# A change to a kernel

A Trainium2 kernel in Tile for eight cores. Each change is traced through the code before it is run; then its result is given, and at the end why.

## The inputs

From the reference program:

~~~python
kernel_name = 'mk_perceiver_d1_seqx_r4_b7184f'
~~~

The reference program's inputs, by name, type and shape, before any split over the cores:

~~~text
x: bfloat16 [1, 256, 256]
ctx_768: bfloat16 [1, 4096, 192]
L0_xattn_Wq: bfloat16 [256, 1024]
L0_xattn_Wk: bfloat16 [192, 1024]
L0_xattn_Wv: bfloat16 [192, 1024]
L0_xattn_Wo: bfloat16 [1024, 256]
L0_xattn_bo: bfloat16 [256]
L0_attn_w_attn: bfloat16 [256, 288]
L0_attn_w_proj: bfloat16 [256, 256]
L0_ffn_router_w: bfloat16 [256, 8]
L0_ffn_router_b: bfloat16 [8]
L0_ffn_routed_w1: bfloat16 [8, 256, 128]
L0_ffn_routed_w3: bfloat16 [8, 256, 128]
L0_ffn_routed_w2: bfloat16 [8, 128, 256]
L0_ffn_shared_w1: bfloat16 [2, 256, 128]
L0_ffn_shared_w3: bfloat16 [2, 256, 128]
L0_ffn_shared_w2: bfloat16 [2, 128, 256]
~~~

## The kernel

This version passes the check below.

~~~python
import concourse.bass as bass
from concourse import mybir
BF = mybir.dt.bfloat16
F32 = mybir.dt.float32
I32 = mybir.dt.int32
ACTF = mybir.ActivationFunctionType
ALU = mybir.AluOpType
AX = mybir.AxisListType
E = mybir.EngineType
NCORES = 8
T = 256
TOK = T // NCORES
EPS = 1e-5
NEG = -1e30
L_LO, L_HI = 1e-20, 1e20
def input_shard_spec():
    heads = (None, ("core_a", "core_b", "hbm"))
    return {"L0_xattn_Wq": heads, "L0_xattn_Wk": heads, "L0_xattn_Wv": heads}
def kernel(tc, ins, outs):
    nc = tc.nc
    x, ctx, out = ins["x"], ins["ctx_768"], outs[0]
    Wq, Wk, Wv = ins["L0_xattn_Wq"], ins["L0_xattn_Wk"], ins["L0_xattn_Wv"]
    Wo, bo = ins["L0_xattn_Wo"], ins["L0_xattn_bo"]
    Wa, Wp = ins["L0_attn_w_attn"], ins["L0_attn_w_proj"]
    RW, RB = ins["L0_ffn_router_w"], ins["L0_ffn_router_b"]
    groups = [list(range(NCORES))]
    with tc.manual_schedule(engines={E.PE, E.DVE, E.Activation, E.Pool, E.SP}), tc.sbuf_pool(name="const", bufs=1) as cp:
        def sb(shape, dt, name):
            return cp.tile(shape, dt, name=name)
        zz = sb([128, 512], BF, "zz")
        nc.vector.memset(zz[:], 0.0)
        xT = sb([128, 2, 256], BF, "xT")
        xt = sb([128, 2, 256], BF, "xt")
        nc.sync.dma_start(out=xt[:], in_=x[0].rearrange("(t p) c -> p t c", p=128))
        def pieces(eng, w, name):
            t = sb([128, 3, 128], BF, name)
            for h in range(2):
                eng.dma_start(out=t[64 * h:64 * h + 64], in_=w[:, :].rearrange("(j p) n -> p j n", p=64))
            return t
        wk3 = pieces(nc.gpsimd, Wk, "wk3")
        wq = sb([128, 2, 128], BF, "wq")
        nc.gpsimd.dma_start(out=wq[:], in_=Wq.rearrange("(c p) n -> p c n", p=128))
        nc.scalar.preload_act_table_set("natural_log_exp_and_others")
        ctxT = sb([128, 5, 2048], BF, "ctxT")
        pairs = ctx[0].rearrange("(n two) c -> n (two c)", two=2)
        def load_ctx(windows, lo, hi):
            c = 64 * windows.start
            nc.sync.dma_start_transpose(ctxT[:, windows, lo:hi], pairs[lo:hi, c:c + 128 * len(range(windows.start, windows.stop, 2))])
        for lo in (0, 512, 1024, 1536):
            load_ctx(slice(0, 5, 2), lo, lo + 512)
            load_ctx(slice(1, 4, 2), lo, lo + 512)
        nc.sync.dma_start_transpose(xT[:], x[0])
        ident = sb([128, 128], BF, "ident")
        nc.gpsimd.memset(ident[:], 0.0)
        nc.gpsimd.affine_select(out=ident[:], in_=ident[:], pattern=[[-1, 128]], base=0, channel_multiplier=1,
                                compare_op=ALU.not_equal, fill=1.0)
        wv3 = pieces(nc.gpsimd, Wv, "wv3")
        maskf = sb([128, 2, 256], BF, "maskf")
        nc.gpsimd.memset(maskf[:], 0.0)
        nc.gpsimd.affine_select(out=maskf[:], in_=maskf[:], pattern=[[-128, 2], [1, 256]], base=0, channel_multiplier=-1,
                                compare_op=ALU.is_ge, fill=NEG)
        ones = sb([128, 128], BF, "ones")
        nc.vector.memset(ones[:], 1.0 / 256)
        coff = sb([128, 128], BF, "coff")
        nc.vector.memset(coff[:], -1.0 / 256)
        cdiag = sb([128, 128], BF, "cdiag")
        nc.gpsimd.tensor_tensor(out=cdiag[:], in0=ident[:], in1=ones[:], op=ALU.subtract)
        epsc = sb([128, 1], F32, "epsc")
        nc.vector.memset(epsc[:], EPS)
        vaug = sb([128, 8, 2, 2, 2, 65], BF, "vaug")
        nc.vector.memset(vaug[:].rearrange("p u e t h d -> p (u e t h) d")[:, :, 64:65], 1.0)
        v2aug = sb([128, 2, 17], BF, "v2aug")
        nc.vector.memset(v2aug[:], 1.0)
        halfi = sb([TOK, TOK], BF, "halfi")
        nc.gpsimd.tensor_scalar(out=halfi[:], in0=ident[0:TOK, 0:TOK], scalar1=0.5, scalar2=None, op0=ALU.mult)
        one1 = sb([128, 128], BF, "one1")
        nc.vector.memset(one1[:], 1.0)
        hm = sb([128, 8, TOK], BF, "hm")
        nc.gpsimd.memset(hm[:], 1.0)
        nc.gpsimd.affine_select(out=hm[:], in_=hm[:], pattern=[[-16, 8], [0, TOK]], base=0, channel_multiplier=1,
                                compare_op=ALU.is_ge, fill=0.0)
        nc.gpsimd.affine_select(out=hm[:], in_=hm[:], pattern=[[16, 8], [0, TOK]], base=15, channel_multiplier=-1,
                                compare_op=ALU.is_ge, fill=0.0)
        cmove = sb([128, 2, 2, 128], BF, "cmove")
        nc.gpsimd.memset(cmove[:], -1.0 / 256)
        for c in range(2):
            for m in range(2):
                nc.gpsimd.affine_select(out=cmove[:, c, m], in_=cmove[:, c, m], pattern=[[-2, 128]], base=128 * c - m,
                                        channel_multiplier=1, compare_op=ALU.not_equal, fill=1.0 - 1.0 / 256)
        bob = sb([128, 2], BF, "bob")
        nc.sync.dma_start(out=bob[:], in_=bo.rearrange("(p m) -> p m", m=2))
        bor = sb([1, 256], BF, "bor")
        nc.sync.dma_start(out=bor[:], in_=bo.rearrange("(o n) -> o n", o=1))
        wo = sb([128, 8, 256], BF, "wo")
        nc.gpsimd.dma_start(out=wo[:], in_=Wo.rearrange("(r p) n -> p r n", p=128))
        wa = sb([128, 2, 288], BF, "wa")
        nc.sync.dma_start(out=wa[:], in_=Wa.rearrange("(p c) n -> p c n", c=2))
        wp = sb([64, 4, 256], BF, "wp")
        for g in range(4):
            nc.sync.dma_start(out=wp[g * 16:(g + 1) * 16, :, :], in_=Wp[g * 64:(g + 1) * 64, :].rearrange("(h d) n -> d h n", d=16))
        rwb = sb([128, 2, 8], BF, "rwb")
        nc.sync.dma_start(out=rwb[:], in_=RW.rearrange("(p c) e -> p c e", c=2))
        rbb = sb([TOK, 8], BF, "rbb")
        nc.sync.dma_start(out=rbb[:], in_=RB.rearrange("(o e) -> o e", o=1).to_broadcast([TOK, 8]))
        w1 = sb([128, 10, 2, 128], BF, "w1")
        w3 = sb([128, 10, 2, 128], BF, "w3")
        w2 = sb([128, 10, 256], BF, "w2")
        for wt, n in ((w1, "w1"), (w3, "w3")):
            for lo, hi, kind in ((0, 8, "routed"), (8, 10, "shared")):
                nc.sync.dma_start(out=wt[:, lo:hi].rearrange("p e c h -> p e (c h)"),
                                  in_=ins["L0_ffn_%s_%s" % (kind, n)].rearrange("e (p c) h -> p e (c h)", c=2))
        nc.sync.dma_start(out=w2[:, 0:8, :], in_=ins["L0_ffn_routed_w2"].rearrange("e p n -> p e n"))
        nc.sync.dma_start(out=w2[:, 8:10, :], in_=ins["L0_ffn_shared_w2"].rearrange("e p n -> p e n"))
        kT = sb([128, 2, 2048], BF, "kT")
        qT = sb([128, 256], BF, "qT")
        oT = sb([128, 256], BF, "oT")
        oall = sb([128, 8, TOK], BF, "oall")
        x1b = sb([128, 2, TOK], BF, "x1b")
        xall = sb([128, 2, 8, TOK], BF, "xall")
        ob = sb([TOK, 256], BF, "ob")
        oball = sb([TOK, 8, 256], BF, "oball")
        okc = sb([TOK, 2], BF, "okc")
        okall = sb([TOK, 8, 2], BF, "okall")
        okm = sb([1, 1], F32, "okm")
        redo = sb([1, 1], I32, "redo")
        masko = sb([128, 2, TOK], BF, "masko")
        xo = sb([128, 2, TOK], BF, "xo")
        woc = sb([128, 8, 256], BF, "woc")
        wpc = sb([64, 4, 256], BF, "wpc")
        wkr = sb([128, 2, 8, 16], BF, "wkr")
        rwf = sb([128, 2, 8], F32, "rwf")
        rbf = sb([TOK, 8], F32, "rbf")
        def centre(w, wc, p, k, name):
            t = sb([p, k, 128], F32, "rowsum" + name)
            nc.gpsimd.tensor_tensor(out=t[:], in0=w[:, :, 0:128], in1=w[:, :, 128:256], op=ALU.add)
            n = 64
            while n:
                nc.gpsimd.tensor_tensor(out=t[:, :, 0:n], in0=t[:, :, 0:n], in1=t[:, :, n:2 * n], op=ALU.add)
                n //= 2
            nc.gpsimd.tensor_scalar(out=t[:, :, 1], in0=t[:, :, 0], scalar1=-1.0 / 256, scalar2=None, op0=ALU.mult)
            nc.gpsimd.tensor_tensor(out=wc[:], in0=w[:], in1=t[:, :, 1:2].to_broadcast([p, k, 256]), op=ALU.add)
        def prepare():
            centre(wo, woc, 128, 8, "o")
            pid = nc.gpsimd.partition_id()
            nc.gpsimd.tensor_copy(masko[:], maskf[:, :, bass.ds(pid * TOK, TOK)])
            nc.gpsimd.tensor_copy(xo[:], xT[:, :, bass.ds(pid * TOK, TOK)])
            nc.gpsimd.tensor_scalar(out=wkr[:], in0=wa[:, :, 256:272].unsqueeze(2).to_broadcast([128, 2, 8, 16]), scalar1=0.25,
                                    scalar2=None, op0=ALU.mult)
            nc.gpsimd.tensor_copy(rwf[:], rwb[:])
            nc.gpsimd.tensor_copy(rbf[:], rbb[:])
        BANK = 2048
        def bank(pool, shape, b, name, dt=F32):
            return pool.tile(shape, dt, name=name, offset=b * BANK)
        def rsqrt(dst, src):
            nc.scalar.activation(dst, src, ACTF.Ln, bias=epsc[:])
            nc.scalar.activation(dst, dst, ACTF.Exp, scale=-0.5)
        on = sb([128, 2, 2, 64], BF, "on")
        rl = sb([128, 2, 2], F32, "rl")
        def normalise(av, rl, name):
            nc.vector.reciprocal(rl[:], av[:, :, :, 64])
            for qt in range(2):
                nc.vector.tensor_tensor(out=on[:, qt], in0=av[:, :, qt, 0:64],
                                        in1=rl[:, :, qt].unsqueeze(2).to_broadcast([128, 2, 64]), op=ALU.mult)
        def transpose_out(pool, b):
            otp = bank(pool, [128, 256], b, "otp%d" % b, BF)
            for qt in range(2):
                nc.tensor.transpose(otp[:, qt * 128:(qt + 1) * 128], on[:, qt].rearrange("p a d -> p (a d)"), ident[:])
            nc.vector.tensor_copy(oT[:], otp[:])
        def count_bad(dst, rl, shape, name):
            ge = sb(shape, F32, name + "g")
            nc.vector.tensor_scalar(out=ge[:], in0=rl, scalar1=L_LO, scalar2=None, op0=ALU.is_ge)
            le = sb(shape, F32, name + "e")
            nc.vector.tensor_scalar(out=le[:], in0=rl, scalar1=L_HI, scalar2=None, op0=ALU.is_le)
            nc.vector.tensor_tensor(out=ge[:], in0=ge[:], in1=le[:], op=ALU.mult)
            nc.vector.tensor_reduce(out=dst, in_=ge[:], axis=AX.X, op=ALU.min)
        ok = sb([128, 2], BF, "ok")
        def cross_fast(pa):
            with tc.sbuf_pool(name="wrk", bufs=10) as wk:
                def pair(n):
                    return [bank(pa, [128, 512], 2 + i, "%s%d" % (n, i)) for i in range(2)]
                st0, st1 = pair("st")
                spare = bank(pa, [128, 512], 1, "spare")
                def warm(n, t=spare):
                    for _ in range(n):
                        nc.tensor.matmul(t[:], zz[:, 0:128], zz[:], start=True, stop=True)
                warm(8)
                st6 = sb([128, 2, 6], F32, "st6")
                mv = sb([128, 2, 2], F32, "mv")
                for t in range(2):
                    nc.vector.bn_stats(out=st6[:, t], in_=xt[:, t])
                for t in range(2):
                    nc.vector.bn_aggr(out=mv[:, t], in_=st6[:, t])
                rstd = sb([128, 2], F32, "rstd")
                rsqrt(rstd[:], mv[:, :, 1])
                xn = sb([128, 2, 256], BF, "xn")
                xnT = sb([128, 2, 256], BF, "xnT")
                xps = [bank(pa, [128, 256], 4 + 2 * c, "xps%d" % c, BF) for c in range(2)]
                for t in range(2):
                    nc.vector.tensor_scalar(out=xn[:, t], in0=xt[:, t], scalar1=mv[:, t, 0:1], scalar2=rstd[:, t:t + 1],
                                            op0=ALU.subtract, op1=ALU.mult)
                    for c in range(2):
                        nc.tensor.transpose(xps[c][:, t * 128:(t + 1) * 128], xn[:, t, c * 128:(c + 1) * 128], ident[:])
                nc.vector.tensor_copy(xnT[:, 0], xps[0][:])
                nc.scalar.copy(xnT[:, 1], xps[1][:])
                kv = {}
                def half(banks, n):
                    return [bank(pa, [128, 256], int(b), "%s%d" % (n, i)) for i, b in enumerate(banks)]
                def project_k(u, banks):
                    ps = kv["k", u] = half(banks, "k%d" % u)
                    for j in range(3):
                        for eo in range(2):
                            r = slice(64 * eo, 64 * eo + 64)
                            nc.tensor.matmul(ps[eo][:], wk3[r, j, :], ctxT[r, 2 * eo + j, u * 256:(u + 1) * 256],
                                             start=(j == 0), stop=(j == 2), skip_group_check=True)
                    for eo in range(2):
                        dst = kT[:, eo, u * 256:(u + 1) * 256]
                        (nc.scalar.copy if u == 0 and eo else nc.vector.tensor_copy)(dst, ps[eo][:])
                def project_v(u, banks):
                    ps = kv["v", u] = half(banks, "v%d" % u)
                    for t in range(2):
                        for j in range(3):
                            for eo in range(2):
                                r = slice(64 * eo, 64 * eo + 64)
                                n = u * 256 + 128 * t
                                nc.tensor.matmul(ps[eo][:, 128 * t:128 + 128 * t], ctxT[r, 2 * eo + j, n:n + 128], wv3[r, j, :],
                                                 start=(t == 0 and j == 0), stop=(j == 2 and t == 1), skip_group_check=True)
                    dst = vaug[:, u].rearrange("p e t h d -> p e (t h) d")[:, :, :, 0:64]
                    for eo in range(2):
                        nc.vector.tensor_copy(dst[:, eo], ps[eo][:].rearrange("p (b d) -> p b d", d=64))
                sc, P = {}, {}
                def scores(k):
                    sc[k] = bank(pa, [128, 2, 2, 256], 4 + 2 * (k % 2), "sc%d" % k)
                    for eo in range(2):
                        for h in range(2):
                            r = slice(64 * h, 64 * h + 64)
                            nc.tensor.matmul(sc[k][:, h, eo], kT[r, eo, k * 128:(k + 1) * 128], qT[r, :], start=True, stop=True, skip_group_check=True)
                    P[k] = wk.tile([128, 2, 2, 256], BF, name="P")
                    nc.scalar.activation(P[k][:], sc[k][:], ACTF.Exp, scale=0.125)
                def attend(k):
                    for eo in range(2):
                        for h in range(2):
                            for qt in range(2):
                                i = (eo * 2 + h) * 2 + qt
                                nc.tensor.matmul(avv[:, h, qt], P[k][:, h, eo, qt * 128:(qt + 1) * 128], vaug[:, k // 2, eo, k % 2, h, :],
                                                 start=(k == 0 and i == 0), stop=(k == 15 and i == 7), skip_group_check=True)
                for c in range(2):
                    nc.tensor.matmul(st1[:, 0:256], wq[:, c, :], xnT[:, c, :], start=(c == 0), stop=(c == 1))
                nc.scalar.copy(qT[:], st1[:, 0:256])
                prepare()
                avv = None
                order = """k0:01 s0 k1:23 s1 v0:01 s2 k2:01 s3 v1:23 s4 k3:01 s5 v2:23 s6 k4:01 s7 a0 a1 s8 k5:20 a2 s9 v3:12 a3 s10 k6:01 a4
                    s11 v4:20 a5 s12 k7:12 a6 s13 v5:01 a7 s14 v6:20 a8 a9 s15 v7:12 a10 a11 a12 a13 a14 a15"""
                for o in order.split():
                    i, _, banks = o[1:].partition(":")
                    if o == "a0":
                        avv = bank(pa, [128, 512], 3, "av")[:, 0:260].rearrange("p (h q d) -> p h q d", h=2, q=2)
                    if banks:
                        (project_k if o[0] == "k" else project_v)(int(i), banks)
                    else:
                        (scores if o[0] == "s" else attend)(int(i))
                normalise(avv, rl, "f")
                transpose_out(pa, 2)
                state = pre(pa, "f")
                return state
        def cross_exact(xa):
            with tc.sbuf_pool(name="xw", bufs=2) as xw:
                dg = sb([128, 2, 2, 128], BF, "dgx")
                for h in range(2):
                    r = slice(64 * h, 64 * h + 64)
                    for qt in range(2):
                        mp = sb([128, 8], F32, "mp%d%d" % (h, qt))
                        for i in range(8):
                            s = bank(xa, [128, 512], i % 2, "xs%d%d%d" % (h, qt, i))
                            nc.tensor.matmul(s[:], qT[r, qt * 128:(qt + 1) * 128], kT[r, i // 4, (i % 4) * 512:(i % 4) * 512 + 512],
                                             start=True, stop=True)
                            nc.vector.tensor_reduce(out=mp[:, i:i + 1], in_=s[:], axis=AX.X, op=ALU.max)
                        nm = sb([128, 1], F32, "nm%d%d" % (h, qt))
                        nc.vector.tensor_reduce(out=nm[:], in_=mp[:], axis=AX.X, op=ALU.max)
                        nc.vector.tensor_scalar(out=dg[:, h, qt], in0=ident[:], scalar1=nm[:], scalar2=-1.0, op0=ALU.mult, op1=ALU.mult)
                avx = bank(xa, [128, 512], 2, "avx")
                avv = avx[:, 0:260].rearrange("p (h q d) -> p h q d", h=2, q=2)
                for k in range(16):
                    sc = bank(xa, [128, 2, 2, 256], 4, "xsc%d" % k)
                    for h in range(2):
                        r = slice(64 * h, 64 * h + 64)
                        for eo in range(2):
                            nc.tensor.matmul(sc[:, h, eo], one1[:], dg[:, h].rearrange("p q n -> p (q n)"),
                                             start=(eo == 0), stop=False, skip_group_check=True)
                        for eo in range(2):
                            nc.tensor.matmul(sc[:, h, eo], kT[r, eo, k * 128:(k + 1) * 128], qT[r, :], start=False, stop=True, skip_group_check=True)
                    P = xw.tile([128, 2, 2, 256], BF, name="xP")
                    nc.scalar.activation(P[:], sc[:], ACTF.Exp, scale=0.125)
                    for eo in range(2):
                        for h in range(2):
                            for qt in range(2):
                                i = (eo * 2 + h) * 2 + qt
                                nc.tensor.matmul(avv[:, h, qt], P[:, h, eo, qt * 128:(qt + 1) * 128], vaug[:, k // 2, eo, k % 2, h, :],
                                                 start=(k == 0 and i == 0), stop=(k == 15 and i == 7), skip_group_check=True)
                normalise(avv, rl, "x")
                transpose_out(xa, 0)
                return pre(xa, "x")
        def pre(pb, nm_):
            s2 = [bank(pb, [128, 512], 4 + kc, "s2%d%s" % (kc, nm_)) for kc in range(2)]
            X = bank(pb, [128, 2, TOK], 6, "X" + nm_)
            O = bank(pb, [TOK, 256], 7, "O" + nm_)
            for kc in range(2):
                nc.tensor.matmul(s2[kc][:], ident[:], masko[:, kc:kc + 1, :].to_broadcast([128, 16, TOK]), start=True, stop=False, skip_group_check=True)
            for m in range(2):
                for c in range(2):
                    nc.tensor.matmul(X[:, m], cmove[:, c, m], xo[:, c, :], start=(m == 0 and c == 0), stop=False, skip_group_check=True)
                    nc.tensor.matmul(X[:, m], (cdiag if c == m else coff)[:], bob[:, c:c + 1].to_broadcast([128, TOK]),
                                     start=False, stop=False, skip_group_check=True)
            for c in range(2):
                nc.tensor.matmul(O[:, c * 128:(c + 1) * 128], xo[:, c, :], ident[:], start=(c == 0), stop=False, skip_group_check=True)
            nc.tensor.matmul(O[:], one1[0:1, 0:TOK], bor[:], start=False, stop=False, skip_group_check=True)
            return s2, X, O
        def rest(cc, pb, exact, state):
            nm_ = "x" if exact else "f"
            s2, X, O = state
            def st(shape, dt, name):
                return sb(shape, dt, name + nm_)
            banks = {"a": 3, "b": 2, "c": 0, "d": 1}
            used = []
            def ps(shape, tag, dt=F32):
                used.append(tag)
                return bank(pb, shape, banks[tag], "t%d%s" % (len(used), nm_), dt)
            def warm(n, tag):
                D = ps([128, 512], tag)
                for _ in range(n):
                    nc.tensor.matmul(D[:], zz[:, 0:128], zz[:], start=True, stop=True)
            def residual(lo, hi):
                for r in range(lo, hi):
                    nc.tensor.matmul(O[:], oall[:, r, :], wo[:, r, :], start=False, stop=False, skip_group_check=True)
            if True:
                cc.remote_dma_broadcast_einops(oall[:], oT[:].rearrange("p (s c) -> p s c", s=8), remote_sem=cc.sems[0],
                                               rearrange="R p S c -> S p R c")
                warm(1, "d")
                if not exact:
                    count_bad(ok[:, 0:1], rl[:].rearrange("p h q -> p (h q)"), [128, 4], "cb")
                cc.wait_inc(cc.sems[0], 16, acquire=[oall[:]])
                for r in range(8):
                    for m in range(2):
                        nc.tensor.matmul(X[:, m], woc[:, r, m:256:2], oall[:, r, :], start=False, stop=(r == 7), skip_group_check=True)
                nc.vector.tensor_copy(x1b[:], X[:])
                cc.remote_dma_broadcast_einops(xall[:], x1b[:], remote_sem=cc.sems[1], repeat="R p b c -> S p b R c")
                if not exact:
                    centre(wp, wpc, 64, 4, "p")
                warm(1, "d")
                sq1 = st([128, 2, TOK], BF, "sq1")
                nc.vector.tensor_tensor(out=sq1[:], in0=x1b[:], in1=x1b[:], op=ALU.mult)
                qp = ps([128, 2, TOK], "a")
                for m in range(2):
                    for c in range(2):
                        nc.tensor.matmul(qp[:, m], wa[:, c, m * 128:(m + 1) * 128], x1b[:, c, :], start=(m == 0 and c == 0), stop=(c == 1), skip_group_check=True)
                v1 = ps([128, TOK], "b")
                for c in range(2):
                    nc.tensor.matmul(v1[:], ones[:], sq1[:, c, :], start=(c == 0), stop=(c == 1))
                rs1 = st([128, TOK], F32, "rs1")
                rsqrt(rs1[:], v1[:])
                warm(2, "d")
                qs = st([128, 2, TOK], BF, "qs")
                nc.vector.tensor_tensor(out=qs[:], in0=qp[:], in1=rs1[:].unsqueeze(1).to_broadcast([128, 2, TOK]), op=ALU.mult)
                qb2 = st([128, 2, 8, TOK], BF, "qb2")
                for m in range(2):
                    nc.vector.tensor_tensor(out=qb2[:, m], in0=hm[:], in1=qs[:, m:m + 1, :].to_broadcast([128, 8, TOK]), op=ALU.mult)
                cc.wait_inc(cc.sems[1], 16, acquire=[xall[:]])
                xa_ = [xall[:, c].rearrange("p r n -> p (r n)") for c in range(2)]
                kp = ps([128, 256], "c")
                for c in range(2):
                    nc.tensor.matmul(kp[:], wkr[:, c].rearrange("p r d -> p (r d)"), xa_[c], start=(c == 0), stop=(c == 1))
                sqa = st([128, 2, 256], BF, "sqa")
                nc.scalar.activation(sqa[:], xall[:].rearrange("p c r n -> p c (r n)"), ACTF.Square)
                vp = ps([128, 2, 16], "d")
                for kc in range(2):
                    for c in range(2):
                        nc.tensor.matmul(vp[:, kc], xa_[c][:, kc * 128:(kc + 1) * 128], wa[:, c, 272:288], start=(kc == 0 and c == 0), stop=(c == 1), skip_group_check=True)
                kT2 = st([128, 256], BF, "kT2")
                rsk = st([128, 2], F32, "rsk")
                vk = ps([128, 2], "b")
                for kc in range(2):
                    for c in range(2):
                        nc.tensor.matmul(vk[:, kc:kc + 1], sqa[:, c, kc * 128:(kc + 1) * 128], ones[:, 0:1], start=(kc == 0 and c == 0), stop=(c == 1), skip_group_check=True)
                if exact:
                    vr = ps([128, 256], "a")
                    for c in range(2):
                        nc.tensor.matmul(vr[:], ones[:], sqa[:, c, :], start=(c == 0), stop=(c == 1))
                    rsr = st([128, 256], F32, "rsr")
                    rsqrt(rsr[:], vr[:])
                    nc.vector.tensor_tensor(out=kT2[:], in0=kp[:], in1=rsr[:], op=ALU.mult)
                    dg2 = st([128, 4, 128], BF, "dg2")
                    mask4 = st([128, 2, 4, TOK], BF, "mask4")
                    nc.vector.tensor_copy(mask4[:], masko[:].unsqueeze(2).to_broadcast([128, 2, 4, TOK]))
                    for g in range(4):
                        sn = ps([128, 256], "c")
                        nc.tensor.matmul(sn[:], qb2[:, g // 2, (g % 2) * 4:(g % 2) * 4 + 4].rearrange("p h q -> p (h q)"), kT2[:], start=True, stop=False, skip_group_check=True)
                        for kc in range(2):
                            nc.tensor.matmul(sn[:, kc * 128:(kc + 1) * 128], mask4[:, kc].rearrange("p h q -> p (h q)"), ident[:], start=False, stop=True, skip_group_check=True)
                        n2 = st([128, 1], F32, "n2%d" % g)
                        nc.vector.tensor_reduce(out=n2[:], in_=sn[:], axis=AX.X, op=ALU.max)
                        nc.vector.tensor_scalar(out=dg2[:, g], in0=ident[:], scalar1=n2[:], scalar2=-1.0, op0=ALU.mult, op1=ALU.mult)
                    for kc in range(2):
                        nc.tensor.matmul(s2[kc][:], one1[:], dg2[:].rearrange("p g n -> p (g n)"), start=False, stop=False, skip_group_check=True)
                else:
                    nc.vector.tensor_copy(kT2[:], kp[:])
                rsqrt(rsk[:], vk[:])
                P2 = st([128, 2, 512], BF, "P2")
                for kc in range(2):
                    for m in range(2):
                        nc.tensor.matmul(s2[kc][:, m * 256:(m + 1) * 256], kT2[:, kc * 128:(kc + 1) * 128],
                                         qb2[:, m].rearrange("p h q -> p (h q)"), start=False, stop=(m == 1), skip_group_check=True)
                    nc.scalar.activation(P2[:, kc], s2[kc][:], ACTF.Exp, scale=1.0 if exact else rsk[:, kc:kc + 1])
                residual(0, 4)
                nc.vector.tensor_tensor(out=v2aug[:, :, 0:16], in0=vp[:], in1=rsk[:].unsqueeze(2).to_broadcast([128, 2, 16]), op=ALU.mult)
                av2 = ps([128, 4, 17], "a")
                for kc in range(2):
                    for g in range(4):
                        nc.tensor.matmul(av2[:, g], P2[:, kc, g * 128:(g + 1) * 128], v2aug[:, kc, :], start=(kc == 0 and g == 0),
                                         stop=(kc == 1 and g == 3), skip_group_check=True)
                residual(4, 8)
                rl2 = st([128, 4], F32, "rl2")
                nc.vector.reciprocal(rl2[:], av2[:, :, 16])
                if not exact:
                    check_l2 = lambda: count_bad(ok[:, 1:2], rl2[:], [128, 4], "sb")
                yn = st([128, 4, 16], BF, "yn")
                nc.vector.tensor_tensor(out=yn[:], in0=av2[:, :, 0:16], in1=rl2[:].unsqueeze(2).to_broadcast([128, 4, 16]), op=ALU.mult)
                ytp = ps([64, 128], "b", BF)
                nc.tensor.transpose(ytp[:], yn[:].rearrange("p g d -> p (g d)"), ident[:])
                yT = st([64, 4, TOK], BF, "yT")
                nc.vector.tensor_copy(yT[:].rearrange("p h q -> p (h q)"), ytp[:])
                for h in range(4):
                    for m in range(2):
                        nc.tensor.matmul(X[:, m], wpc[:, h, m:256:2], yT[:, h, :], start=False, stop=(h == 3), skip_group_check=True)
                if not exact:
                    check_l2()
                    okp = ps([TOK, 2], "a")
                    nc.tensor.matmul(okp[:], one1[:, 0:TOK], ok[:], start=True, stop=True)
                    nc.scalar.copy(okc[:], okp[:])
                    cc.remote_dma_broadcast_einops(okall[:], okc[:], remote_sem=cc.sems[3], repeat="R p c -> S p R c")
                x2b = st([128, 2, TOK], BF, "x2b")
                nc.vector.tensor_copy(x2b[:], X[:])
                sq2 = st([128, 2, TOK], BF, "sq2")
                nc.vector.tensor_tensor(out=sq2[:], in0=x2b[:], in1=x2b[:], op=ALU.mult)
                x2f = st([128, 2, TOK], F32, "x2f")
                nc.vector.tensor_copy(x2f[:], X[:])
                H1 = ps([128, 10, TOK], "c")
                H3 = ps([128, 10, TOK], "d")
                v2 = ps([128, TOK + 1], "a")
                def up(hp, wt, es):
                    for e in es:
                        for c in range(2):
                            nc.tensor.matmul(hp[:, e], wt[:, e, c, :], x2b[:, c, :], start=(e == 0 and c == 0), stop=(c == 1), skip_group_check=True)
                up(H1, w1, range(0, 5))
                for c in range(2):
                    nc.tensor.matmul(v2[:, 0:TOK], ones[:], sq2[:, c, :], start=(c == 0), stop=(c == 1), skip_group_check=True)
                nc.tensor.matmul(v2[:, TOK:TOK + 1], zz[:, 0:128], ones[:, 0:1], start=False, stop=False, skip_group_check=True)
                for c in range(2):
                    nc.tensor.matmul(v2[0:TOK, TOK:TOK + 1], sq2[:, c, :], ones[:, 0:1], start=False, stop=(c == 1), skip_group_check=True)
                lgp = ps([TOK, 8], "b")
                for c in range(2):
                    nc.tensor.matmul(lgp[:], x2f[:, c, :], rwf[:, c, :], start=(c == 0), stop=(c == 1))
                up(H1, w1, range(5, 10))
                up(H3, w3, range(10))
                for h in range(4):
                    nc.tensor.matmul(O[:], yT[:, h, :], wp[:, h, :], start=False, stop=False, skip_group_check=True)
                rs2 = st([128, TOK + 1], F32, "rs2")
                rsqrt(rs2[:], v2[:])
                nc.scalar.preload_act_table_set("silu_and_others")
                rsb = rs2[:, 0:TOK].unsqueeze(1).to_broadcast([128, 10, TOK])
                lg = st([TOK, 8], F32, "lg")
                nc.vector.scalar_tensor_tensor(out=lg[:], in0=lgp[:], scalar=rs2[0:TOK, TOK:TOK + 1], in1=rbf[:], op0=ALU.mult, op1=ALU.add)
                mx = st([TOK, 8], F32, "mx")
                nc.vector.max(out=mx[:], in_=lg[:])
                mid = st([TOK, 1], F32, "mid")
                nc.vector.tensor_scalar(out=mid[:], in0=mx[:, 0:1], scalar1=mx[:, 1:2], scalar2=-0.5, op0=ALU.add, op1=ALU.mult)
                h1 = st([128, 10, TOK], F32, "h1")
                nc.vector.tensor_tensor(out=h1[:], in0=H1[:], in1=rsb, op=ALU.mult)
                th = st([TOK, 8], F32, "th")
                nc.scalar.activation(th[:], lg[:], ACTF.Tanh, bias=mid[:])
                s1 = st([128, 10, TOK], BF, "s1")
                nc.scalar.activation(s1[:], h1[:], ACTF.Silu)
                msk = st([TOK, 8], F32, "msk")
                nc.vector.tensor_scalar(out=msk[:], in0=lg[:], scalar1=mx[:, 1:2], scalar2=None, op0=ALU.is_ge)
                h3 = st([128, 10, TOK], BF, "h3")
                nc.vector.tensor_tensor(out=h3[:], in0=H3[:], in1=rsb, op=ALU.mult)
                gt = st([TOK, 8], BF, "gt")
                nc.vector.scalar_tensor_tensor(out=gt[:], in0=th[:], scalar=1.0, in1=msk[:], op0=ALU.add, op1=ALU.mult)
                G = ps([128, 8, TOK], "b")
                for e in range(8):
                    nc.tensor.matmul(G[:, e], gt[:, e:e + 1].to_broadcast([TOK, 128]), halfi[:], start=(e == 0), stop=True, skip_group_check=True)
                hh = st([128, 10, TOK], BF, "hh")
                u = st([128, 8, TOK], BF, "u")
                nc.vector.tensor_tensor(out=u[:], in0=s1[:, 0:8], in1=h3[:, 0:8], op=ALU.mult)
                nc.vector.tensor_tensor(out=hh[:, 8:10], in0=s1[:, 8:10], in1=h3[:, 8:10], op=ALU.mult)
                for i in range(2):
                    nc.vector.tensor_tensor(out=hh[:, 4 * i:4 * i + 4], in0=u[:, 4 * i:4 * i + 4], in1=G[:, 4 * i:4 * i + 4], op=ALU.mult)
                if not exact:
                    cc.wait_inc(cc.sems[3], 16, acquire=[okall[:]])
                    nc.vector.tensor_reduce(out=okm[:], in_=okall[0:1], axis=AX.XY, op=ALU.min)
                    nc.vector.tensor_scalar(out=redo[:], in0=okm[:], scalar1=127.5, scalar2=None, op0=ALU.is_lt)
                for e in (8, 9, 0, 1, 2, 3, 4, 5, 6, 7):
                    nc.tensor.matmul(O[:], hh[:, e, :], w2[:, e, :], start=False, stop=(e == 7), skip_group_check=True)
                nc.vector.tensor_copy(ob[:], O[:])
                cc.remote_dma_broadcast_einops(oball[:], ob[:], remote_sem=cc.sems[2], repeat="R p c -> S p R c")
                cc.wait_inc(cc.sems[2], 16, acquire=[oball[:]])
            nc.sync.dma_start(out=out[0].rearrange("(r p) c -> p r c", p=TOK), in_=oball[:])
        shared = [oall[:], xall[:], oball[:]]
        with tc.collective(replica_groups=groups, shared_outs=shared + [okall[:]], sems=4) as cc, tc.psum_pool(name="pp", bufs=1) as pp:
            rest(cc, pp, False, cross_fast(pp))
        flag = nc.values_load(redo[0:1, 0:1], min_val=0, max_val=1)
        with tc.If(flag > 0, preferred_fallthrough_block=False):
            with tc.collective(replica_groups=groups, shared_outs=shared, sems=3) as cc, tc.psum_pool(name="px", bufs=1) as pp:
                rest(cc, pp, True, cross_exact(pp))
~~~

## The check

Each version is built for the chip and then run in the instruction-level simulator with its race detector on. The run must end, and the outputs must be finite and agree with the reference within bounds. A version can fail by a data race, a semaphore race, a deadlock, NaN or inf, wrong values, a read of memory that it has not written, or a refusal by the build. The simulator fills memory that was never written with NaN and refuses most reads of bytes that still belong to an earlier tile. Tile gives a tile its slot at its first write; tiles of one tag take their slots in the order in which the code first writes them, while other ready work may be reordered; a deadlock over slots is found when the kernel is built.

## Change 1, to the kernel above

~~~diff
--- before.py
+++ after.py
@@ -139,16 +139,13 @@
                 n //= 2
             nc.gpsimd.tensor_scalar(out=t[:, :, 1], in0=t[:, :, 0], scalar1=-1.0 / 256, scalar2=None, op0=ALU.mult)
             nc.gpsimd.tensor_tensor(out=wc[:], in0=w[:], in1=t[:, :, 1:2].to_broadcast([p, k, 256]), op=ALU.add)
-        def prepare():
-            centre(wo, woc, 128, 8, "o")
-            pid = nc.gpsimd.partition_id()
-            nc.gpsimd.tensor_copy(masko[:], maskf[:, :, bass.ds(pid * TOK, TOK)])
-            nc.gpsimd.tensor_copy(xo[:], xT[:, :, bass.ds(pid * TOK, TOK)])
+        def prepare_attention():
             nc.gpsimd.tensor_scalar(out=wkr[:], in0=wa[:, :, 256:272].unsqueeze(2).to_broadcast([128, 2, 8, 16]), scalar1=0.25,
                                     scalar2=None, op0=ALU.mult)
             nc.gpsimd.tensor_copy(rwf[:], rwb[:])
             nc.gpsimd.tensor_copy(rbf[:], rbb[:])
         BANK = 2048
+        SPLIT = 12
         def bank(pool, shape, b, name, dt=F32):
             return pool.tile(shape, dt, name=name, offset=b * BANK)
         def rsqrt(dst, src):
@@ -227,6 +224,23 @@
                     dst = vaug[:, u].rearrange("p e t h d -> p e (t h) d")[:, :, :, 0:64]
                     for eo in range(2):
                         nc.vector.tensor_copy(dst[:, eo], ps[eo][:].rearrange("p (b d) -> p b d", d=64))
+                def project(u):
+                    kp_ = bank(pa, [128, 2, 256], 0, "pk%d" % u)
+                    vp_ = bank(pa, [128, 2, 256], 1, "pv%d" % u)
+                    for i in range(2):
+                        for j in range(3):
+                            r = slice(64 * i, 64 * i + 64)
+                            nc.tensor.matmul(kp_[:, i], wk3[r, j, :], ctxT[r, 2 * i + j, u * 256:(u + 1) * 256],
+                                             start=(i == 0 and j == 0), stop=(j == 2), skip_group_check=True)
+                            o = 1 - i
+                            r = slice(64 * o, 64 * o + 64)
+                            for t in range(2):
+                                n = u * 256 + 128 * t
+                                nc.tensor.matmul(vp_[:, o, 128 * t:128 + 128 * t], ctxT[r, 2 * o + j, n:n + 128], wv3[r, j, :],
+                                                 start=(i == 0 and j == 0 and t == 0), stop=(j == 2 and t == 1), skip_group_check=True)
+                    nc.vector.tensor_copy(kT[:, :, u * 256:(u + 1) * 256], kp_[:])
+                    dst = vaug[:, u].rearrange("p e t h d -> p e (t h) d")[:, :, :, 0:64]
+                    nc.vector.tensor_copy(dst, vp_[:].rearrange("p e (b d) -> p e b d", d=64))
                 sc, P = {}, {}
                 def scores(k):
                     sc[k] = bank(pa, [128, 2, 2, 256], 4 + 2 * (k % 2), "sc%d" % k)
@@ -240,26 +254,37 @@
                     for eo in range(2):
                         for h in range(2):
                             for qt in range(2):
-                                i = (eo * 2 + h) * 2 + qt
-                                nc.tensor.matmul(avv[:, h, qt], P[k][:, h, eo, qt * 128:(qt + 1) * 128], vaug[:, k // 2, eo, k % 2, h, :],
-                                                 start=(k == 0 and i == 0), stop=(k == 15 and i == 7), skip_group_check=True)
+                                for rt in range(2 if k < SPLIT else 1):
+                                    r = slice(64 * rt, 64 * rt + 64) if k < SPLIT else slice(0, 128)
+                                    i = (eo * 2 + h) * 2 + qt
+                                    nc.tensor.matmul(avv[rt][:, h, qt], P[k][r, h, eo, qt * 128:(qt + 1) * 128], vaug[r, k // 2, eo, k % 2, h, :],
+                                                     start=(k == 0 and i == 0), stop=(k == (15, SPLIT - 1)[rt] and i == 7), skip_group_check=True)
                 for c in range(2):
                     nc.tensor.matmul(st1[:, 0:256], wq[:, c, :], xnT[:, c, :], start=(c == 0), stop=(c == 1))
                 nc.scalar.copy(qT[:], st1[:, 0:256])
-                prepare()
                 avv = None
-                order = """k0:01 s0 k1:23 s1 v0:01 s2 k2:01 s3 v1:23 s4 k3:01 s5 v2:23 s6 k4:01 s7 a0 a1 s8 k5:20 a2 s9 v3:12 a3 s10 k6:01 a4
-                    s11 v4:20 a5 s12 k7:12 a6 s13 v5:01 a7 s14 v6:20 a8 a9 s15 v7:12 a10 a11 a12 a13 a14 a15"""
+                hi = sb([128, 2, 2, 65], BF, "hi")
+                lo = sb([128, 2, 2, 65], BF, "lo")
+                order = """k0:01 s0 k1:23 s1 v0:01 s2 k2:01 s3 v1:23 s4 k3:01 s5 v2:23 s6 k4:01 s7 v3:23 p5 s8 v4:23 s9 s10 p6 s11 a0 a1
+                    s12 a2 p7 s13 a3 a4 s14 a5 a6 a7 s15 a8 a9 a10 a11 m0 a12 a13 a14 m1 a15"""
                 for o in order.split():
                     i, _, banks = o[1:].partition(":")
                     if o == "a0":
-                        avv = bank(pa, [128, 512], 3, "av")[:, 0:260].rearrange("p (h q d) -> p h q d", h=2, q=2)
-                    if banks:
+                        avv = [bank(pa, [128, 512], 2 + t, "av%d" % t)[:, 0:260].rearrange("p (h q d) -> p h q d", h=2, q=2) for t in range(2)]
+                    if o == "m0":
+                        nc.vector.tensor_copy(hi[:], avv[1])
+                        nc.vector.tensor_tensor(out=lo[:], in0=avv[1], in1=hi[:], op=ALU.subtract)
+                    elif o == "m1":
+                        for part in (hi, lo):
+                            nc.tensor.matmul(avv[0].rearrange("p h q d -> p (h q d)"), ident[:], part[:].rearrange("p h q d -> p (h q d)"),
+                                             start=False, stop=False, skip_group_check=True)
+                    elif banks:
                         (project_k if o[0] == "k" else project_v)(int(i), banks)
                     else:
-                        (scores if o[0] == "s" else attend)(int(i))
+                        {"s": scores, "a": attend, "p": project}[o[0]](int(i))
+                avv = avv[0]
                 normalise(avv, rl, "f")
-                transpose_out(pa, 2)
+                transpose_out(pa, 0)
                 state = pre(pa, "f")
                 return state
         def cross_exact(xa):
@@ -336,6 +361,7 @@
                                                rearrange="R p S c -> S p R c")
                 warm(1, "d")
                 if not exact:
+                    prepare_attention()
                     count_bad(ok[:, 0:1], rl[:].rearrange("p h q -> p (h q)"), [128, 4], "cb")
                 cc.wait_inc(cc.sems[0], 16, acquire=[oall[:]])
                 for r in range(8):
@@ -503,6 +529,10 @@
                 cc.remote_dma_broadcast_einops(oball[:], ob[:], remote_sem=cc.sems[2], repeat="R p c -> S p R c")
                 cc.wait_inc(cc.sems[2], 16, acquire=[oball[:]])
             nc.sync.dma_start(out=out[0].rearrange("(r p) c -> p r c", p=TOK), in_=oball[:])
+        centre(wo, woc, 128, 8, "o")
+        pid = nc.gpsimd.partition_id()
+        nc.gpsimd.tensor_copy(masko[:], maskf[:, :, bass.ds(pid * TOK, TOK)])
+        nc.gpsimd.tensor_copy(xo[:], xT[:, :, bass.ds(pid * TOK, TOK)])
         shared = [oall[:], xall[:], oball[:]]
         with tc.collective(replica_groups=groups, shared_outs=shared + [okall[:]], sems=4) as cc, tc.psum_pool(name="pp", bufs=1) as pp:
             rest(cc, pp, False, cross_fast(pp))
~~~

### Trace

1. Hunks in order.
 - `prepare` loses `centre`, `masko`, `xo` and becomes `prepare_attention`; `SPLIT = 12` is added.
 - `project(u)` is new: `kp_` in PSUM bank 0, `vp_` in bank 1, written by matmuls on 64-row slices.
 - `attend` splits the contraction into two 64-row parts for k < 12, into `avv[0]` (bank 2) and `avv[1]` (bank 3).
 - `order` is new: `p5 p6 p7` replace k5–k7 and v5–v7; `m0` and `m1` merge bank 3 into bank 2 through `hi` and `lo`.
 - `transpose_out` moves from bank 2 to bank 0.
 - `prepare_attention()` goes into `rest`, after the first broadcast; `centre(wo…)`, `pid`, `masko`, `xo` go before the collective.

2. The moved writers. `pre` reads `masko` and `xo`, and `rest` reads `woc`; all three are now written by code that precedes `rest(cc, pp, False, cross_fast(pp))`. Their sources `wo`, `maskf`, `xT` are loaded or built above. `wkr` is read by `kp`, `rwf` by `lgp`, `rbf` by `lg`, each after `prepare_attention()` in the text. The exact pass runs after the fast one, so those bytes exist there too. Tile tracks each dependency, and this closes.

3. Does every block have its K and V before use? k0–k4 and v0–v4 cover blocks 0–9. `p5` precedes s10 (u = 5), `p6` precedes s12 (u = 6), and `p7` comes after a2 and precedes s14 (u = 7). On the V side, a10 needs u = 5, a12 u = 6 and a14 u = 7, all earlier. Every `s` precedes its `a`.

4. Slots of `P`: bufs is 10, but s0–s11 come before a0, so twelve tiles are wanted. The Exp of s10 needs P0's slot, released by a0. Can a0 be reached? On PE: the s10 matmuls write banks 4–5 and need Exp 8; `p6` needs only DVE copies; the s11 matmuls write banks 6–7 and need Exp 9; then a0 reads P0. None of these needs Exp 10. After a0 and a1, Exp 10 and 11 run. The s12 matmuls need Exp 10 (done), and Exp 12 waits for a2, which follows s12 on PE and needs only P2. s13 needs Exp 11, Exp 13 needs a3; s14 needs Exp 12 (a2), Exp 14 needs a4; s15 needs Exp 13 (a3), Exp 15 needs a5. No cycle appears, provided PE's ready work may pass the stalled Exp.

5. Split attention. For k < 12, rt = 0 reads partitions 0–63 and writes bank 2; rt = 1 reads 64–127 and writes bank 3. Do two row tiles meet in one bank? Not here: bank 3 only gets the upper tile. From a12 on, a 128-row matmul writes bank 2; it includes row group 0, so it cannot run beside the lower tile. `start` at k = 0, i = 0 is issued once per bank, clearing that bank's bits; later slices find clear bits and overwrite, then accumulate. `stop` falls at k = 15 for rt 0 and k = 11 for rt 1.

6. Merge. `m0` follows a11, so avv[1] is complete. `hi` is its bf16 copy, `lo` the bf16 remainder; the subtract has one PSUM and one SBUF input, legal on VectorE. `m1` adds both through `ident` with `start=False` to bits that a0 set, giving addition over 260 columns. a15 follows. The values are right to about 16 bits.

7. `project(u)`, by shape. `kp_` is [128, 2, 256] fp32 = 2048 bytes, exactly one bank, and so is `vp_`. `start` is set once per bank: (i 0, j 0) for K, (i 0, j 0, t 0) for V. Later halves find clear bits and overwrite. The copies into `kT[:, :, u*256…]` and the `vaug` view match in shape, [128, 2, 256] and [128, 2, 4, 64].

8. `project(u)`, by row tile. With i = 0, `wk3[r, j, :]` has r = 0–63 and writes `kp_[:, 0]` in bank 0; `vp_` has o = 1, r = 64–127, and writes `vp_[:, 1]` in bank 1. With i = 1 the roles swap: K uses rows 64–127 and writes `kp_[:, 1]`, still bank 0; V uses rows 0–63 and writes `vp_[:, 0]`, still bank 1. So each bank gets writes from both row tiles, all 128 output partitions, hence every quadrant. `project_k` had kept `ps[eo]` in a separate bank per tile.

9. What orders the swap? Run u = 5 at its middle: K(i 0, j 2), rows 0–63, bank 0, 256 columns; V(t 0) and V(t 1), rows 64–127, bank 1, 128 columns each; then K(i 1, j 0), rows 64–127, bank 0. The last waits for the upper rows after 2 × 128 = 256 columns, while the lower K streams 256 columns beside them. The pair is meant to end together, so the timing keeps them apart by a few ns at most. Next V(i 1, j 0, t 0), on rows 0–63, goes to bank 1 just behind V(i 0, j 2, t 1) on rows 64–127.

10. Is there a semaphore or a covering matmul at the swap? No copy, wait or 128-row matmul sits between i = 0 and i = 1. Both halves belong to one tile, so Tile has no release between them and leaves two TensorE instructions to queue order. The Trainium skill's PSUM page says different row tiles may not access one bank at the same time, that software must synchronise them, and that such writes raised a collision or silently wrong sums. The TensorE page does say matmuls start and end in program order, but it also lets matmuls on different row groups overlap, about 4 ns apart; program order therefore does not keep the writes disjoint. This stays open as a fault, three times over (p5, p6, p7).

11. Remaining places. `transpose_out(pa, 0)` reuses bank 0 after pk7's copy to `kT`, a tracked release. X, O and s2 take banks 6, 7, 4, 5 after Exp 14 and 15, and avv[0] in bank 2 is held until `normalise`. `hi` and `lo` add 520 bytes each per partition, a small growth. `count_bad` still reads `rl`.

12. Weighing. The slot order of step 4 closes, and the values of steps 5–7 are sound. The one fault is the shared bank of steps 8–10: two row tiles write bank 0, and two write bank 1, with only queue order between them. The forecast is a PSUM bank conflict in `project(5)`; the doubt is that the column counts balance so that the overlap may be judged absent.

Verdict before the run: it fails with a data race (chance of passing: 27 in 100).

### Result

The version failed with a data race.

~~~text
concourse.bass_interp.WorkerRaceCondition: Worker process crashed during simulation: 1 (exit code 1), 2 (exit code 1), 3 (exit code 1), 4 (exit code 1), 5 (exit code 1), 6 (exit code 1), 7 (exit code 1), 8 (exit code 1)
Worker 1 raised bass_rust.PsumBankConflict: PSUM bank conflict (core 0): PE WRITE(pk5_446) and the earlier PE WRITE(pk5_446) both use PSUM bank 0, partitions 0-31, and nothing orders them: the earlier instruction is PE instruction #262 and engine PE is only synchronized with PE instructions through #216. PSUM collision: two Tensor Engine matmuls from different row tiles (stationary operands at SBUF partitions 0 and 64, tiling mode 64x128) write the same PSUM bank quadrant (partitions 0-127 and 0-127) without ordering. The PE array runs different row tiles of one tiling mode concurrently; on tr [cut]
Prior Instruction I-454 :  PE Matmult out=[dt.float32@pk5_446_set:[[512, 128], [1, 256]]] in=[dt.bfloat16@ctxT_110_set+5376:[[10240, 64], [1, 256]], dt.bfloat16@wk3_104_set+256:[[384, 64], [1, 128]]] start_tensor_calc=False stop_tensor_calc=True tile_size=(64, 128) tile_position=(0, 0) ldweights=False  layer=timed_kernel
Current Instruction I-457 :  PE Matmult out=[dt.float32@pk5_446_set+256:[[512, 128], [1, 256]]] in=[dt.bfloat16@ctxT_110_set+660736:[[10240, 64], [1, 256]], dt.bfloat16@wk3_104_set+24576:[[384, 64], [1, 128]]] start_tensor_calc=False stop_tensor_calc=False tile_size=(64, 128) tile_position=(64, 0) ldweights=False  layer=timed_kernel
Prior Instruction Traceback:
File "kernel.py", line 538, in kernel
rest(cc, pp, False, cross_fast(pp))
File "kernel.py", line 284, in cross_fast
{"s": scores, "a": attend, "p": project}[o[0]](int(i))
File "kernel.py", line 233, in project
nc.tensor.matmul(kp_[:, i], wk3[r, j, :], ctxT[r, 2 * i + j, u * 256:(u 
~~~

## Trying a fix

Step 10 found it. I-454 is K(i 0, j 2) at tile position (0, 0), I-457 is K(i 1, j 0) at (64, 0); both write `pk5_446`, bank 0. Each bank must belong to one row tile, as in `project_k`; `vp_` in bank 1 has the same slip.

~~~diff
--- before.py
+++ after.py
@@ -226,10 +226,9 @@
                         nc.vector.tensor_copy(dst[:, eo], ps[eo][:].rearrange("p (b d) -> p b d", d=64))
                 def project(u):
-                    kp_ = bank(pa, [128, 2, 256], 0, "pk%d" % u)
-                    vp_ = bank(pa, [128, 2, 256], 1, "pv%d" % u)
+                    ps = [bank(pa, [128, 2, 256], e, "pkv%d%d" % (u, e)) for e in range(2)]
                     for i in range(2):
                         for j in range(3):
                             r = slice(64 * i, 64 * i + 64)
-                            nc.tensor.matmul(kp_[:, i], wk3[r, j, :], ctxT[r, 2 * i + j, u * 256:(u + 1) * 256],
+                            nc.tensor.matmul(ps[i][:, 0], wk3[r, j, :], ctxT[r, 2 * i + j, u * 256:(u + 1) * 256],
                                              start=(i == 0 and j == 0), stop=(j == 2), skip_group_check=True)
                             o = 1 - i
@@ -237,9 +236,10 @@
                             for t in range(2):
                                 n = u * 256 + 128 * t
-                                nc.tensor.matmul(vp_[:, o, 128 * t:128 + 128 * t], ctxT[r, 2 * o + j, n:n + 128], wv3[r, j, :],
+                                nc.tensor.matmul(ps[o][:, 1, 128 * t:128 + 128 * t], ctxT[r, 2 * o + j, n:n + 128], wv3[r, j, :],
                                                  start=(i == 0 and j == 0 and t == 0), stop=(j == 2 and t == 1), skip_group_check=True)
-                    nc.vector.tensor_copy(kT[:, :, u * 256:(u + 1) * 256], kp_[:])
                     dst = vaug[:, u].rearrange("p e t h d -> p e (t h) d")[:, :, :, 0:64]
-                    nc.vector.tensor_copy(dst, vp_[:].rearrange("p e (b d) -> p e b d", d=64))
+                    for e in range(2):
+                        nc.vector.tensor_copy(kT[:, e, u * 256:(u + 1) * 256], ps[e][:, 0])
+                        nc.vector.tensor_copy(dst[:, e], ps[e][:, 1].rearrange("p (b d) -> p b d", d=64))
                 sc, P = {}, {}
                 def scores(k):
~~~

Bank 0 now takes only rows 0–63, bank 1 only rows 64–127, and the alternation of K and V stays. The first matmul in each bank still carries `start`: K(i 0, j 0) and V(i 0, j 0, t 0); the other half finds clear bits. Each tile still fills 2048 bytes. Two copies become four, all after the matmuls. The remaining risk is a hidden fault in the split attention, the merge or the later reuse of banks. Chance of passing: 85 in 100.

The patched version passed the check.

The pass confirms the shared banks as the fault; the patched version was not run on a chip. The patch cures it, keeps the alternation of K and V, and gives up the single copy per bank and the K copy's independence of V's last matmuls. "Each bank must belong to one row tile" is too strong: an ordering between the tiles would do. "Bank 0 now takes only rows 0–63" holds inside `project`; `transpose_out(pa, 0)` writes it from all 128 rows.

## Why change 1 failed

The Trainium skill's PSUM page gives the rule: two row tiles of one tiling mode may not write one bank and quadrant without an order, and disjoint columns do not help. Before the change, `project_k` and `project_v` kept one bank per `eo`. A chip is exposed too: that page measured error 1004 at four or more columns per matmul, and these have 128 or 256.

The trace in hindsight. The forecast was right. Steps 8 and 10 decided it, and they hold. Step 9's "by a few ns at most" is a timing guess that no page supports for this sequence. The result settles the doubt of step 12: the checker asks for an ordering, so balanced column counts do not help. Bank 1, which step 12 also names, was not reported; in the patched version each bank gets one row tile within `project`. The slot order of step 4 is borne out by the patched version, which keeps that `order` and passes, as do the split attention of step 5 and the merge of step 6.

To carry over. When matmuls on fewer than 128 rows share PSUM banks, list for each bank and quadrant which row tiles write it. Disjoint columns and queue order do not separate two row tiles of one tiling mode there; give each its own bank, or order the one after the other has finished.
